# A change to a kernel

A Trainium2 kernel in raw Bass. Each change is traced through the code before it is run; then its result is given, and at the end why.

## The inputs

From the reference program:

~~~python
kernel_name = 'mk_seq_preln_d1_jaxref_r8_f6f91c'
~~~

The reference program's inputs, by name, type and shape:

~~~text
L0_attn_x: float32 [16, 256, 128]
L0_attn_Wd_q_w: float32 [128, 64]
L0_attn_Wd_q_b: float32 [64]
L0_attn_Wu_q_w: float32 [64, 128]
L0_attn_Wu_q_b: float32 [128]
L0_attn_Wq_r_w: float32 [64, 128]
L0_attn_Wq_r_b: float32 [128]
L0_attn_Wk_r_w: float32 [128, 128]
L0_attn_Wk_r_b: float32 [128]
L0_attn_Wd_kv_w: float32 [128, 64]
L0_attn_Wd_kv_b: float32 [64]
L0_attn_Wu_k_w: float32 [64, 128]
L0_attn_Wu_k_b: float32 [128]
L0_attn_Wu_v_w: float32 [64, 128]
L0_attn_Wu_v_b: float32 [128]
L0_attn_Wo_w: float32 [128, 128]
L0_attn_Wo_b: float32 [128]
L0_ffn_gate_w: float32 [128, 24]
L0_ffn_gate_b: float32 [24]
L0_ffn_w1: float32 [24, 128, 512]
L0_ffn_b1: float32 [24, 512]
L0_ffn_w2: float32 [24, 512, 128]
L0_ffn_b2: float32 [24, 128]
~~~

## The kernel

This version passes the check below. Parts that the changes do not touch are left out, as marked.

~~~python
from contextlib import ExitStack
import numpy as np
import concourse.bass as bass
from concourse import mybir
F32 = mybir.dt.float32
BF16 = mybir.dt.bfloat16
U32 = mybir.dt.uint32
I32 = mybir.dt.int32
ALU = mybir.AluOpType
ACT = mybir.ActivationFunctionType
AX = mybir.AxisListType
P = 128
NB, S, D = 16, 256, 128
H, HD = 16, 8
DQ = 64
NE, DF, TOPK = 24, 512, 2
FC = DF // P
QT = S // P
T = NB * S
NT = T // P
NG = 4
NQ = H // NG
NP = 3
QW = NG * HD
# ... lines 25 to 27 left out
REG = T + P
ROWW = D + 4
TILES = (TOPK * T + NE * (P - 1)) // P
UNROLL = 4
TILES = -(-TILES // UNROLL) * UNROLL
CHUNK = 4
PADT, PLAN = 2, 15
C_ID, C_TRI, C_ONE = 0, P, 2 * P
C_COS = 3 * P
C_SIN = C_COS + 2 * S
# ... lines 38 to 42 left out
W_D = 0
W_U = W_D + P
W_KR = W_U + 5 * P
W_O = W_KR + 2 * P
W_G = W_O + P
# ... lines 48 to 55 stand in the diff
    c = np.zeros((P, NCONST), np.float32)
    p = np.arange(P)
    c[:, C_ID:C_ID + P] = np.eye(P)
    c[:, C_TRI:C_TRI + P] = p[:, None] < p[None, :]
    c[:, C_ONE:C_ONE + P] = 1.0
    ids = np.arange(D // 2, dtype=np.float32)
    theta = (np.float32(10000.0) ** (np.float32(-2.0) * ids) / np.float32(D // 2)).astype(np.float32)
    angle = (np.arange(S, dtype=np.float32)[:, None] * theta[None, :]).astype(np.float32)
# ... lines 64 to 67 left out
    for i in range(2):
        c[:, C_COS + i * S:C_COS + (i + 1) * S] = cos
        c[:, C_SIN + i * S:C_SIN + (i + 1) * S] = sin
    c[:, C_EXP:C_EXP + NE] = np.arange(NE)
    c[:, C_BASE:C_BASE + NE] = np.arange(NE) * REG
    c[:, C_PART] = p
    c[:, C_PAD] = TOPK * T
    return c
# ... lines 76 to 82 stand in the diff
        def ps(name, shape):
            return ctx.enter_context(nc.psum_tensor(name, shape, F32))
        def sem(name):
            return ctx.enter_context(nc.semaphore(name))
        dispatched = nc.dram_tensor("dispatched", ((NE + 1) * REG, ROWW), F32, kind="Internal").ap()
        parts_out = nc.dram_tensor("parts_out", (2, NP, D * S), BF16, kind="Internal").ap()
        results = nc.dram_tensor("results", (TOPK * T, D), F32, kind="Internal").ap()
        x_all = sb("x_all", [P, NT, D])
# ... lines 91 to 109 stand in the diff
        turn1 = sb("turn1", [P, 2 * S])
        turn2 = sb("turn2", [P, 2 * S])
        qk = sb("qk", [P, 2 * S])
        rest = sb("rest", [P, 2 * S])
        qkp = sb("qkp", [P, 2, NP, S], BF16)
        vst = sb("vst", [P, QT, D])
        vm = [sb(f"vm{i}", [P, QT, NQ, NG * 2 * QW]) for i in range(2)]
        mx = [sb(f"mx{i}", [P, QT, NG]) for i in range(2)]
# ... lines 118 to 128 left out
        mv2 = sb("mv2", [P, QT, 2])
        ve2 = sb("ve2", [P, QT])
        rstd2 = sb("rstd2", [P, QT])
# ... lines 132 to 147 left out
        table = sb("table", [1, 2, P], I32)
        ends = sb("ends", [1, NE], I32)
        padt = sb("padt", [P, ROWW])
        gates = sb("gates", [P, NT, TOPK])
        gtmp = sb("gtmp", [P, 2, NT])
# ... lines 153 to 159 stand in the diff
        s2 = [ps(f"s2_{i}", [P, QT, S]) for i in range(2)]
        pv = [ps(f"pv{i}", [P, 2, S]) for i in range(2)]
        pa = ps("pa", [P, 512])
        pb = ps("pb", [P, 512])
        tps = [pa, pb]
        hps = s2
        yps = s1
        def own_columns(i, first):
            v = vm[i][:, :, :, :]
            return bass.AP(tensor=v.tensor, offset=v.offset + first,
                           ap=[v.ap[0], [NG * 2 * QW, QT * NQ], [2 * QW + HD, NG], [1, HD]])
# ... lines 171 to 178 stand in the diff
        sums_done, inv_st = sem("sums_done"), sem("inv_st")
        max_in = [sem(f"max_in{j}") for j in range(NQ)]
        part1_done, rest_done, part2_done, part3_done = sem("part1_done"), sem("rest_done"), sem("part2_done"), sem("part3_done")
        stored_parts, spread_in, neg_st = sem("stored_parts"), sem("spread_in"), sem("neg_st")
        s2_full, exp_done, pv_full, norm_st = sem("s2_full"), sem("exp_done"), sem("pv_full"), sem("norm_st")
        ln1_st, rstd1_st, xn_done, xb_done = sem("ln1_st"), sem("rstd1_st"), sem("xn_done"), sem("xb_done")
        xT_full, xT_done, ct_full, ct_done = sem("xT_full"), sem("xT_done"), sem("ct_full"), sem("ct_done")
        r1_full, r1_done, r2_full, r2_done = sem("r1_full"), sem("r1_done"), sem("r2_full"), sem("r2_done")
        turn_st, qk_full, qk_done = sem("turn_st"), sem("qk_full"), sem("qk_done")
        v_full, vst_done, v_done = sem("v_full"), sem("vst_done"), sem("v_done")
        wo_full, x2_done, ln2_st, rstd2_st, xn2_done = sem("wo_full"), sem("x2_done"), sem("ln2_st"), sem("rstd2_st"), sem("xn2_done")
# ... lines 190 to 196 stand in the diff
        tT_full, tT_done, ridx_done, w1_done = sem("tT_full"), sem("tT_done"), sem("ridx_done"), sem("w1_done")
        h_full, gelu_done, y_full, y_done = sem("h_full"), sem("gelu_done"), sem("y_full"), sem("y_done")
        back = [sem(f"back{i}") for i in range(NT // CHUNK)]
        weighed, summed, final, stored = sem("weighed"), sem("summed"), sem("final"), sem("stored")
        def wait(eng, s, value):
            if isinstance(value, int) and value <= 0:
                return
            eng.wait_ge(s, value)
        def known_count(eng, value):
            return value if isinstance(value, int) else eng.compute_val(value)
        def wait_apart(eng, s, value):
            if isinstance(value, int):
                wait(eng, s, value)
                return
            value = known_count(eng, value)
            eng.wait_ge(ld_c, 16)
            eng.wait_ge(s, value)
        def pipeline(eng, step):
            step(0, 0)
            step(1, 1)
            with eng.Fori(0, (NB - 4) // 2) as i:
                for odd in range(2):
                    step(i * 2 + (2 + odd), odd)
            for b in range(NB - 2, NB + 2):
                step(b, b % 2)
        def tile_pipeline(eng, step):
            turns = TILES // UNROLL
            for k in range(UNROLL):
                step(0, k)
            with eng.Fori(1, turns - 1) as turn:
                for k in range(UNROLL):
                    step(turn, k)
# ... lines 229 to 235 stand in the diff
                self.n = self.turn * UNROLL + self.slot
                self.pair = self.slot % 2
                self.real = not isinstance(self.n, int) or 0 <= self.n < TILES
        def expert_of(eng, tile):
            return eng.value_load(table[0:1, 0, bass.ds(tile.n, 1)], min_val=0, max_val=NE - 1)
        class Held:
            def __init__(self, b):
                known = isinstance(b, int)
                self.attend, self.lead, self.project = (not known or b + i < NB for i in range(3))
                self.route, self.send = (not known or 0 <= b - i < NB for i in (1, 2))
        def leading(b, s, q):
# ... lines 247 to 252 stand in the diff
            xv = x_in.rearrange("p (t d) -> p t d", t=NT)
            sp.dma_start(x_all[:, 0:2 * QT, :], xv[:, 0:2 * QT, :]).then_inc(ld_x0, 16)
            sp.dma_start(consts[:, :], c_in).then_inc(ld_c, 16)
            sp.dma_start(wts[:, :], w_in).then_inc(ld_w, 16)
            sp.dma_start(brow[:, :], r_in.partition_broadcast(P)).then_inc(ld_r, 16)
            sp.dma_start(x_all[:, 2 * QT:NT, :], xv[:, 2 * QT:NT, :]).then_inc(ld_x, 16)
            sp.dma_start(rows[:, :, :], rows_in.rearrange("p (t k) -> p t k", t=NT)).then_inc(ld_x, 16)
            w1v = w1_in.rearrange("p (e f) -> p e f", e=NE)
            w2v = w2_in.rearrange("p (e c d) -> p e c d", e=NE, c=FC)
            def spread_rows(m, s):
                done, read, scored = (known_count(sp, n) for n in ((m + 1), m * SPREAD, (m - 1) * H))
                stores = known_count(sp, (m + 1) * 16)
                wait(sp, part3_done, done)
# ... lines 266 to 272 left out
                for i in range(NP):
                    sp.dma_start(qrows[s][w * i:w * (i + 1), :, :],
                                 q[i][None, :].broadcast_to([NP, D * S])).then_inc(spread_in, 16)
                sp.dma_start(krows[s][0:KR, :, :],
                             k.rearrange("i f -> (i f)")[None, :].broadcast_to([NP, NP * D * S])).then_inc(spread_in, 16)
            def add_maxima(m, s, j):
                wait(sp, mt_done, m * NQ + (j + 1))
                sp.dma_start(qrows[s][KR:KR + NP, NG * j:NG * j + NG, :], mrow[j % 2][:, :]).then_inc(max_in[j], 16)
            def step(b, s):
                held = Held(b)
                for q in range(NQ):
                    if held.lead if q == NQ - 1 else held.attend:
# ... lines 285 to 297 stand in the diff
            sp.wait_ge(s2_full, NB * H)
            for e in range(0, free, 4):
# ... lines 300 to 309 stand in the diff
                t = Tile(turn, k, 0)
                if not t.real:
                    return
                first = sp.value_load(table[0:1, 1, bass.ds(t.n, 1)], min_val=0, max_val=NE * REG)
                wait(sp, tT_full, t.n - (UNROLL - 1))
                wait(sp, ridx_done, t.n - (UNROLL - 1))
                sp.dma_start(tin[t.slot][:, :], dispatched[bass.ds(first, P), :]).then_inc(tile_in[t.slot], 16)
            tile_pipeline(sp, step)
            for u in range(UNROLL):
                sp.wait_ge(tile_out[u], 16 * (TILES // UNROLL))
            sp.wait_ge(w1_done, TILES)
            rv = results.rearrange("(t p k) d -> p t (k d)", p=P, k=TOPK)
            for c in range(NT // CHUNK):
                sp.dma_start(chunk(c).rearrange("p t k d -> p t (k d)"), rv[:, c * CHUNK:(c + 1) * CHUNK, :]).then_inc(back[c], 16)
            ov = out.rearrange("p (t d) -> p t d", t=NT)
            for c in range(NT // CHUNK):
                sp.wait_ge(final, c + 1)
                sp.dma_start(ov[:, c * CHUNK:(c + 1) * CHUNK, :], x_all[:, c * CHUNK:(c + 1) * CHUNK, :]).then_inc(stored, 16)
            sp.wait_ge(stored, 16 * (NT // CHUNK))
        @block.tensor
        def _(pe):
            def pass1(m, s, h):
                if h == 0:
                    wait(pe, spread_in, (m + 1) * SPREAD)
                wait(pe, max_done, m * H + (h - 1))
                for t in range(QT):
                    mm = nc.tensor.matmul(s1[h % 2][:, t, :], qrows[s][0:KR, h, t * P:(t + 1) * P],
                                          krows[s][0:KR, h, :], start=True, stop=True)
                mm.then_inc(s1_full, 1)
# ... lines 339 to 345 left out
            def pass2(b, s, h):
                if h % NG == 0:
                    wait(pe, max_in[h // NG], (b + 1) * 16)
# ... lines 349 to 373 left out
            def rotary(b, turned, full):
                if turned:
                    wait(pe, r1_done, b + 1)
# ... lines 377 to 382 left out
            def plain(b):
                wait(pe, r2_done, b + 1)
# ... lines 385 to 418 left out
            def step(b, s):
                held = Held(b)
# ... lines 421 to 474 left out
            pe.wait_ge(ld_c, 16)
            pe.wait_ge(ld_w, 16)
            pe.wait_ge(set_v, 8)
            for m in range(2):
                x_turned(m)
# ... lines 480 to 489 stand in the diff
            pipeline(pe, step)
            pe.wait_ge(plan_st, PLAN)
            pe.wait_ge(rank_done, NB + 1)
            for i in range(2):
                mm = nc.tensor.transpose(pa[0:1, i * P:(i + 1) * P], place_[:, i:i + 1], ident)
            mm.then_inc(table_full, 1)
            pe.wait_ge(table_done, 1)
            pe.wait_ge(ld_w2, 80)
            def turn_tile(t):
                wait(pe, tile_in[t.slot], (t.turn + 1) * 16)
                wait(pe, tT_done, t.n - 1)
                nc.tensor.transpose(tps[t.pair][:, 0:P], tin[t.slot][:, 0:D], ident).then_inc(tT_full, 1)
            def hidden(t):
                wait(pe, tT_done, t.n + 1)
                wait(pe, w1_done, t.n + 1)
# ... lines 505 to 511 stand in the diff
                wait(pe, y_done, t.n - 1)
                for c in range(FC):
                    mm = nc.tensor.matmul(yps[t.pair][:, 0, 0:D], hT[t.pair][:, c, :],
                                          w2[:, bass.ds(e, 1), c, :].rearrange("p o d -> p (o d)"), start=(c == 0), stop=(c == FC - 1))
                mm.then_inc(y_full, 1)
            def tile_step(turn, k):
                after, now, before = Tile(turn, k, 1), Tile(turn, k, 0), Tile(turn, k, -1)
# ... lines 519 to 529 left out
        def _(act):
            def exponents(b, h):
                if h % NG == 0:
                    wait(act, pv_full, b * H + (h - NG))
# ... lines 534 to 556 left out
            def take_sums(b, s):
                wait(act, pv_full, (b + 1) * H)
                wait(act, norm_st, b)
                for j in range(NQ):
                    r = QW * (2 * (j % 2) + 1)
                    last = nc.scalar.copy(sums[QW * j:QW * (j + 1), :], pv[s][r:r + QW, j // 2, :])
                last.then_inc(sums_done, 1)
# ... lines 564 to 566 left out
            def step(b, s):
                held = Held(b)
# ... lines 569 to 589 left out
            act.wait_ge(ld_w, 16)
            for m in range(2):
                wait(act, vst_done, m)
                take_xT(m)
                take_ct(m)
                first_part(m)
# ... lines 596 to 601 stand in the diff
            def tile_step(turn, k):
                t = Tile(turn, k, 0)
                if not t.real:
                    return
                e = expert_of(act, t)
                wait(act, h_full, t.n + 1)
                wait(act, y_full, t.n - 1)
                for c in range(FC):
                    last = nc.scalar.activation(hT[t.pair][:, c, :], hps[t.pair][:, :, :].rearrange("p a s -> p (a s)")[:, c * P:(c + 1) * P],
                                                ACT.Gelu, bias=wts[:, bass.ds(e * FC + (W_B1 + c), 1)])
                last.then_inc(gelu_done, 1)
            tile_pipeline(act, tile_step)
        @block.vector
        def _(dve):
            def maximum(m, s, j, g):
                h = NG * j + g
                wait(dve, s1_full, m * H + (h + 1))
                nc.vector.tensor_reduce(mx[j % 2][:, :, g], s1[h % 2][:, :, :], AX.X, ALU.max).then_inc(max_done, 1)
            def split_maxima(m, s, j):
                n = m * NQ + j
                x, xp = mx[j % 2][:, :, :], mxp[j % 2]
                wait(dve, max_done, m * H + NG * (j + 1))
                wait(dve, mt_full, n - 1)
                nc.vector.tensor_copy(xp[:, :, 0, :], x).then_inc(split_st, 1)
                wait(dve, split_st, n * 3 + 1)
                nc.vector.tensor_tensor(xp[:, :, 1, :], x, xp[:, :, 0, :], ALU.subtract).then_inc(split_st, 1)
                nc.vector.tensor_tensor(mrest[:, :, :], x, xp[:, :, 0, :], ALU.subtract).then_inc(split_st, 1)
                wait(dve, split_st, n * 3 + 3)
                nc.vector.tensor_tensor(xp[:, :, 2, :], mrest[:, :, :], xp[:, :, 1, :], ALU.subtract).then_inc(split_done, 1)
            def stats(b, st, mv, done):
                for t in range(QT):
                    nc.vector.bn_stats(st[:, t, :], x_all[:, bass.ds(b * QT + t, 1), :].rearrange("p o d -> p (o d)")).then_inc(done, 1)
# ... lines 634 to 645 stand in the diff
                wait(dve, turn_st, b * 2)
                if free:
                    wait(dve, qk_done, b)
                nc.vector.tensor_tensor(turn[:, :], pb[:, :], consts[:, col:col + 2 * S], ALU.mult).then_inc(done, 1)
            def take_qk(b):
                wait(dve, qk_full, b + 1)
                wait(dve, turn_st, (b + 1) * 2)
                wait(dve, rest_done, b)
                nc.vector.tensor_tensor(qk[:, :], pb[:, :], turn1[:, :], ALU.add).then_inc(qk_done, 1)
            def take_values(b):
                wait(dve, v_full, b + 1)
                wait(dve, v_done, b)
                nc.vector.tensor_tensor(vst[:, :, :], pb[:, 0:S].rearrange("p (t d) -> p t d", t=QT),
                                        brow[:, None, R_V:R_V + P].broadcast_to([P, QT, D]), ALU.add).then_inc(vst_done, 1)
            def normalise_out(b, s):
# ... lines 661 to 664 left out
                for j in range(NQ):
                    o, r = slice(QW * j, QW * (j + 1)), 2 * QW * (j % 2)
                    last = nc.vector.tensor_tensor(outT[o, :], pv[s][r:r + QW, j // 2, :], sums[o, :], ALU.mult)
                last.then_inc(norm_st, 1)
            def take_out(b):
# ... lines 670 to 672 left out
                nc.vector.tensor_tensor(xs, pa[:, 0:S].rearrange("p (t d) -> p t d", t=QT), xs, ALU.add).then_inc(x2_done, 1)
                wait_apart(dve, x2_done, b + 1)
                stats(b, st2, mv2, ln2_st)
            def normalise_rows(b):
                wait(dve, rstd2_st, (b + 1) * 2)
                wait(dve, sent, b * (QT * TOPK * 16))
                for t in range(QT):
                    src = x_all[:, bass.ds(b * QT + t, 1), :].broadcast_to([P, TOPK, D])
                    last = nc.vector.tensor_scalar(pay[:, t, :, 0:D], src, mv2[:, t, 0:1], rstd2[:, t:t + 1],
                                                   ALU.subtract, ALU.mult)
                last.then_inc(xn2_done, 1)
            TOP = 8
            def choose(b):
                wait(dve, gate_full, b + 1)
                nc.vector.tensor_tensor(sc[:, :, :], pa[:, 0:QT * NE].rearrange("p (t e) -> p t e", t=QT),
                                        brow[:, None, R_G:R_G + NE].broadcast_to([P, QT, NE]), ALU.add).then_inc(sc_done, 1)
# ... lines 689 to 694 left out
                nc.vector.tensor_copy(top_all[:, bass.ds(b * QT, QT), :], top8[:, :, 0:TOPK]).then_inc(top_st, 1)
                wait(dve, top_st, b * TOP + 5)
                nc.vector.tensor_copy(argf[:, :, :], arg8[:, :, 0:TOPK]).then_inc(top_st, 1)
                wait(dve, top_st, b * TOP + 6)
                nc.vector.tensor_tensor(oh[:, :, :], argf[:, :, :].rearrange("p t k -> p (t k)")[:, :, None].broadcast_to([P, QT * TOPK, NE]),
                                        consts[:, None, C_EXP:C_EXP + NE].broadcast_to([P, QT * TOPK, NE]), ALU.is_equal).then_inc(top_st, 1)
# ... lines 701 to 703 left out
                nc.vector.tensor_tensor(chosen[:, :, :], ov[:, :, 0, :], ov[:, :, 1, :], ALU.add).then_inc(chosen_done, 1)
                nc.vector.engine_nop().then_inc(top_st, 1)
            POS = 3
            def place(b, s):
                wait(dve, rank_full, b + 1)
                wait(dve, rank_done, b + 1)
                nc.vector.tensor_tensor(rk[s][:, :, :], pa[:, 0:(QT + 1) * NE].rearrange("p (t e) -> p t e", e=NE),
                                        rk[1 - s][:, QT:QT + 1, :].broadcast_to([P, QT + 1, NE]), ALU.add).then_inc(rank_done, 1)
                wait(dve, rank_done, b + 2)
                nc.vector.tensor_tensor(ohrk[:, :, :].rearrange("p (t k) e -> p t k e", k=TOPK),
                                        oh[:, :, :].rearrange("p (t k) e -> p t k e", k=TOPK),
                                        rk[s][:, 0:QT, None, :].broadcast_to([P, QT, TOPK, NE]), ALU.mult).then_inc(pos_st, 1)
                wait(dve, pos_st, b * POS + 1)
                nc.vector.tensor_reduce(posf[:, :], ohrk[:, :, :], AX.X, ALU.add).then_inc(pos_st, 1)
                wait(dve, pos_st, b * POS + 2)
# ... lines 719 to 726 stand in the diff
                    if held.route and (q, g) == (3, 0):
                        normalise_rows(b - 1)
                    if held.project and (q, g) == (2, 3):
                        take_qk(b + 2)
                    if lead:
                        maximum(*leading(b, s, q), g)
                        if g == NG - 1:
                            split_maxima(*leading(b, s, q))
                    if held.project:
# ... lines 736 to 741 left out
                        elif (q, g) == (3, 0):
                            take_values(b + 2)
                    if held.send and (q, g) == (0, 3):
                        place(b - 2, s)
                    if held.route:
                        if (q, g) == (1, 0):
                            normalise_out(b - 1, 1 - s)
                        elif (q, g) == (2, 0):
# ... lines 750 to 762 stand in the diff
            nc.vector.tensor_copy(ident16[:, :], ident).then_inc(set_v, 1)
            nc.vector.tensor_copy(rk[1][:, QT, :], consts[:, C_BASE:C_BASE + NE]).then_inc(rank_done, 1)
            nc.vector.memset(pay[:, :, :, D:ROWW], 0.0).then_inc(set_v, 1)
            normalise_x(0)
            dve.wait_ge(ld_w, 16)
            for i in range(2):
                c = W_B + 1 + 3 * i
                nc.vector.tensor_scalar(biasqk[:, i, :], consts[:, C_COS:C_COS + S], wts[:, c + 1:c + 2], wts[:, c:c + 1],
                                        ALU.mult, ALU.add).then_inc(bias_st, 1)
            dve.wait_ge(bias_st, 2)
            for i in range(2):
# ... lines 774 to 804 stand in the diff
            link(nc.vector.tensor_copy(count[:, 1, :], counti[:, :]))
            link(nc.vector.tensor_tensor_scan(count[:, 2, :], consts[:, C_ONE:C_ONE + NE], count[:, 1, :], 0.0, ALU.mult, ALU.add))
            part = consts[:, C_PART:C_PART + 1]
            link(nc.vector.tensor_scalar(past[:, 0, :], count[:, 2, :], part, None, ALU.is_le))
            link(nc.vector.tensor_tensor(past[:, 1, :], past[:, 0, :], count[:, 1, :], ALU.mult))
            link(nc.vector.tensor_reduce(place_[:, 2:4], past[:, :, :], AX.X, ALU.add))
            link(nc.vector.tensor_scalar(place_[:, 0:1], place_[:, 2:3], float(NE - 1), None, ALU.min))
            link(nc.vector.tensor_tensor(place_[:, 3:4], part, place_[:, 3:4], ALU.subtract))
            link(nc.vector.tensor_scalar(place_[:, 2:3], place_[:, 2:3], float(REG), None, ALU.mult))
            link(nc.vector.scalar_tensor_tensor(place_[:, 1:2], place_[:, 3:4], float(P), place_[:, 2:3], ALU.mult, ALU.add))
            link(nc.vector.tensor_scalar(place_[:, 1:2], place_[:, 1:2], float(NE * REG), None, ALU.min))
# ... lines 816 to 824 stand in the diff
                nc.vector.tensor_copy(tT[t.pair][:, :], tps[t.pair][:, 0:P]).then_inc(tT_done, 1)
# ... lines 826 to 848 stand in the diff
            take_tile(t0)
            tile_pipeline(dve, tile_step)
            dve.wait_ge(gexp_done, 1)
            nc.vector.tensor_scalar(gtmp[:, 0, :], gtmp[:, 1, :], 1.0, None, ALU.add).then_inc(gate_st, 1)
            dve.wait_ge(gate_st, 2)
            nc.vector.reciprocal(gates[:, :, 0], gtmp[:, 0, :]).then_inc(gate_st, 1)
            dve.wait_ge(gate_st, 3)
            nc.vector.tensor_tensor(gates[:, :, 1], gtmp[:, 1, :], gates[:, :, 0], ALU.mult).then_inc(gate_st, 1)
            dve.wait_ge(gate_st, 4)
            for c in range(NT // CHUNK):
                dve.wait_ge(back[c], 16)
                y = chunk(c).rearrange("p t k d -> p (t k) d")
                g = gates[:, c * CHUNK:(c + 1) * CHUNK, :].rearrange("p t k -> p (t k)")[:, :, None]
                nc.vector.tensor_tensor(y, y, g.broadcast_to([P, CHUNK * TOPK, D]), ALU.mult).then_inc(weighed, 1)
                dve.wait_ge(weighed, c + 1)
# ... lines 864 to 874 stand in the diff
                nc.gpsimd.tensor_tensor(xs, xs, brow[:, None, R_O:R_O + D].broadcast_to([P, QT, D]), ALU.add).then_inc(xb_done, 1)
            def sum_turns(b):
                wait(pool, r1_done, b + 1)
                wait(pool, r2_done, b + 1)
                nc.gpsimd.tensor_tensor(turn1[:, :], turn1[:, :], turn2[:, :], ALU.add).then_inc(turn_st, 1)
                wait(pool, turn_st, b * 2 + 1)
                nc.gpsimd.tensor_tensor(turn1[:, :], turn1[:, :], biasqk[:, :, :].rearrange("p i s -> p (i s)"),
                                        ALU.add).then_inc(turn_st, 1)
            def leave(b):
                wait(pool, part1_done, b + 1)
                wait(pool, part3_done, b)
                nc.gpsimd.tensor_tensor(rest[:, :].rearrange("p (z s) -> p z s", z=2), qk[:, :].rearrange("p (z s) -> p z s", z=2),
                                        qkp[:, :, 0, :], ALU.subtract).then_inc(rest_done, 1)
            def third_part(b):
                wait(pool, part2_done, b + 1)
                nc.gpsimd.tensor_tensor(qkp[:, :, 2, :], rest[:, :].rearrange("p (z s) -> p z s", z=2),
                                        qkp[:, :, 1, :], ALU.subtract).then_inc(part3_done, 1)
            def give_values(b, s):
                wait(pool, vst_done, b + 1)
                wait_apart(pool, pv_full, (b - 1) * H)
                nc.gpsimd.tensor_copy(own_columns(s, 0),
                                      vst[:, :, :].rearrange("p t (j g d) -> p (t j) g d", j=NQ, g=NG)).then_inc(v_done, 1)
            def send(b, s):
                wait(pool, xn2_done, b + 1)
                nc.gpsimd.tensor_copy(pay[:, :, :, D].bitcast(U32),
                                      rows[:, bass.ds(b * QT, QT), :]).then_inc(idx_done, 1)
                wait(pool, idx_done, b + 1)
                wait_apart(pool, pos_st, (b + 1) * 3)
                for t in range(QT):
                    for k in range(TOPK):
                        n = t * TOPK + k
                        nc.gpsimd.indirect_dma_start(
                            dispatched, bass.IndirectOffsetOnAxis(ap=pos[:, n:n + 1], axis=0),
# ... lines 908 to 915 stand in the diff
                    give_values(b + 1, 1 - s)
                if held.project:
# ... lines 918 to 924 stand in the diff
            nc.gpsimd.memset(powers[:, 0, :], -0.5).then_inc(set_p, 1)
# ... lines 926 to 934 stand in the diff
            pool.wait_ge(bias_st, 4)
            for m in range(2):
                add_out_bias(m)
                sum_turns(m)
                leave(m)
# ... lines 940 to 945 stand in the diff
                t = Tile(turn, k, -1)
                if not t.real:
                    return
                wait_apart(pool, y_done, t.n + 1)
                nc.gpsimd.indirect_dma_start(results, bass.IndirectOffsetOnAxis(ap=ridx[t.slot][:, 0:1], axis=0),
                                             yo[t.slot][:, :], None, bounds_check=TOPK * T - 1,
                                             oob_is_err=False).then_inc(tile_out[t.slot], 16)
            tile_pipeline(pool, tile_step)
            for c in range(NT // CHUNK):
                pool.wait_ge(summed, c + 1)
                xs = x_all[:, c * CHUNK:(c + 1) * CHUNK, :]
                nc.gpsimd.tensor_tensor(xs, xs, chunk(c)[:, :, 0, :], ALU.add).then_inc(final, 1)
def kernel(**inputs):
# ... lines 959 to 968 left out
    upper = np.concatenate([heads(a["attn_Wu_q_w"]), heads(a["attn_Wq_r_w"]), heads(turned(a["attn_Wq_r_w"]))], 1)
    lower = np.concatenate([heads(a["attn_Wu_k_w"]), a["attn_Wu_v_w"]], 1)
    b1 = a["ffn_b1"].reshape(NE, FC, P).transpose(2, 0, 1).reshape(P, NE * FC)
    weights = np.concatenate([
        a["attn_Wd_q_w"], a["attn_Wd_kv_w"], np.pad(upper, ((0, DQ), (0, 0))), np.pad(lower, ((DQ, 0), (0, 0))),
        heads(a["attn_Wk_r_w"]), heads(turned(a["attn_Wk_r_w"])), a["attn_Wo_w"], a["ffn_gate_w"], b1,
# ... lines 975 to 984 stand in the diff
    aps = [nc.dram_tensor("in_" + k, v.shape, mybir.dt.from_np(v.dtype), kind="ExternalInput").ap() for k, v in arrays.items()]
    out = nc.dram_tensor("out", (P, NT * D), F32, kind="ExternalOutput").ap()
    build(nc, *aps, out)
    r = run_bass_kernel_spmd(nc, [{"in_" + k: v for k, v in arrays.items()}], core_ids=[0])
    got = r.results[0]["out"]
    return got.reshape(P, NT, D).transpose(1, 0, 2).reshape(NB, S, D)
~~~

## The check

Each version is built for the chip and then run in the instruction-level simulator with its race detector on. The run must end, and the outputs must be finite and agree with the reference within bounds. A version can fail by a data race, a semaphore race, a deadlock, NaN or inf, wrong values, a read of memory that it has not written, or a refusal by the build. The simulator fills memory that was never written with NaN and refuses most reads of bytes that still belong to an earlier tile.

## Change 1, to the kernel above

~~~diff
--- before.py
+++ after.py
@@ -48,8 +48,8 @@
 W_B1 = W_G + NE
 W_B = W_B1 + NE * FC
 NW = W_B + 7
-R_V, R_O, R_G, R_B2 = 0, P, 2 * P, 2 * P + NE
-NR = R_B2 + NE * D
+R_V, R_O, R_G = 0, P, 2 * P
+NR = R_G + NE
 def by_dimension():
     return np.arange(D).reshape(H, HD).T.reshape(-1)
 def shape_constants():
@@ -76,7 +76,7 @@
 def result_rows():
     p, t, k = np.ogrid[0:P, 0:NT, 0:TOPK]
     return (TOPK * (P * t + p) + k).astype(np.uint32).reshape(P, NT * TOPK)
-def build(nc, x_in, w_in, r_in, w1_in, w2_in, c_in, rows_in, out):
+def build(nc, x_in, w_in, r_in, b2_in, w1_in, w2_in, c_in, rows_in, out):
     with ExitStack() as ctx:
         def sb(name, shape, dt=F32):
             return ctx.enter_context(nc.sbuf_tensor(name, shape, dt))
@@ -91,19 +91,19 @@
         consts = sb("consts", [P, NCONST])
         wts = sb("wts", [P, NW])
         brow = sb("brow", [P, NR])
-        w1 = sb("w1", [P, NE, DF])
+        w1 = sb("w1", [P, NE, DF + D])
         w2 = sb("w2", [P, NE, FC, D])
         rows = sb("rows", [P, NT, TOPK], U32)
         top_all = sb("top_all", [P, NT, TOPK])
         tri16 = sb("tri16", [P, P], BF16)
         one16 = sb("one16", [P, P], BF16)
         ident16 = sb("ident16", [P, P], BF16)
-        powers = sb("powers", [P, 2, QT])
+        powers = sb("powers", [P, 2, NT])
         biasqk = sb("biasqk", [P, 2, S])
-        st1 = sb("st1", [P, QT, 6])
-        mv1 = sb("mv1", [P, QT, 2])
-        ve1 = sb("ve1", [P, QT])
-        rstd1 = sb("rstd1", [P, QT])
+        st1 = sb("st1", [P, NT, 6])
+        mv1 = sb("mv1", [P, NT, 2])
+        ve1 = sb("ve1", [P, NT])
+        rstd1 = sb("rstd1", [P, NT])
         xn = sb("xn", [P, QT, D])
         xnT = sb("xnT", [P, S])
         ct = sb("ct", [P, S])
@@ -153,7 +153,8 @@
         tin = [sb(f"tin{i}", [P, ROWW]) for i in range(UNROLL)]
         ridx = [sb(f"ridx{i}", [P, 1], U32) for i in range(UNROLL)]
         tT = [sb(f"tT{i}", [P, P]) for i in range(2)]
-        w1s = [sb(f"w1s{i}", [P, DF]) for i in range(2)]
+        w1s = [vm[i // 2][:, :, :, :].rearrange("p t j f -> p (t j f)")[:, i % 2 * (DF + D):(i % 2 + 1) * (DF + D)]
+               for i in range(UNROLL)]
         hT = [pr[i][:, :, 0, 0:P] for i in range(2)]
         yo = [sb(f"yo{i}", [P, D]) for i in range(UNROLL)]
         s1 = [ps(f"s1_{i}", [P, QT, S]) for i in range(2)]
@@ -171,8 +172,8 @@
         ident = consts[:, C_ID:C_ID + P]
         mturn = pa[0:NP * NG, 0:S]
         SPREAD = 16 * (NP + 1)
-        ld_x0, ld_c, ld_w, ld_x, ld_r, ld_w1, ld_w2 = (sem(n) for n in (
-            "ld_x0", "ld_c", "ld_w", "ld_x", "ld_r", "ld_w1", "ld_w2"))
+        ld_x0, ld_c, ld_w, ld_x, ld_r, ld_w1, ld_b2, ld_w2 = (sem(n) for n in (
+            "ld_x0", "ld_c", "ld_w", "ld_x", "ld_r", "ld_w1", "ld_b2", "ld_w2"))
         set_v, set_p, bias_st = sem("set_v"), sem("set_p"), sem("bias_st")
         s1_full, max_done, split_st, split_done = sem("s1_full"), sem("max_done"), sem("split_st"), sem("split_done")
         mt_full, mt_done = sem("mt_full"), sem("mt_done")
@@ -190,7 +191,7 @@
         x2T_full, x2T_done, gate_full, sc_done = sem("x2T_full"), sem("x2T_done"), sem("gate_full"), sem("sc_done")
         top_st, chosen_done, rank_full, rank_done = sem("top_st"), sem("chosen_done"), sem("rank_full"), sem("rank_done")
         pos_st, idx_done, sent = sem("pos_st"), sem("idx_done"), sem("sent")
-        plan_st, table_full, table_done, pads_out = sem("plan_st"), sem("table_full"), sem("table_done"), sem("pads_out")
+        plan_st, table_full, table_done, pads_out, ends_done = sem("plan_st"), sem("table_full"), sem("table_done"), sem("pads_out"), sem("ends_done")
         gate_st, gexp_done = sem("gate_st"), sem("gexp_done")
         tile_in = [sem(f"tile_in{i}") for i in range(UNROLL)]
         tile_out = [sem(f"tile_out{i}") for i in range(UNROLL)]
@@ -229,7 +230,8 @@
             for k in range(UNROLL + 1):
                 step(turns - 1 + k // UNROLL, k % UNROLL)
         def chunk(c):
-            return w1[:, 2 * c:2 * c + 2, :].rearrange("p a f -> p (a f)").rearrange("p (t k d) -> p t k d", t=CHUNK, k=TOPK)
+            n = CHUNK * TOPK * D
+            return w1[:, :, :].rearrange("p e f -> p (e f)")[:, c * n:(c + 1) * n].rearrange("p (t k d) -> p t k d", t=CHUNK, k=TOPK)
         class Tile:
             def __init__(self, turn, k, ahead):
                 self.turn, self.slot = turn + (k + ahead) // UNROLL, (k + ahead) % UNROLL
@@ -247,6 +249,12 @@
             return (b, s, q + 2) if q < 2 else (b + 1, 1 - s, q - 2)
         def turning(b, s, q):
             return (b, s, q + 1) if q < NQ - 1 else (b + 1, 1 - s, 0)
+        def pad(eng, first):
+            eng.wait_ge(ends_done, 1)
+            with eng.Fori(0, NE // 8) as i:
+                for k in range(4):
+                    end = eng.value_load(ends[0:1, bass.ds(i * 4 + (first + k), 1)], min_val=0, max_val=NE * REG - P)
+                    eng.dma_start(dispatched[bass.ds(end, P), :], padt[:, :]).then_inc(pads_out, 16)
         block = ctx.enter_context(nc.Block())
         @block.sync
         def _(sp):
@@ -285,13 +293,14 @@
                         add_maxima(*turning(b, s, q))
                 if not isinstance(b, int):
                     e = (b - 2) * (NE // (NB - 4))
-                    sp.dma_start(w1[:, bass.ds(e, NE // (NB - 4)), :], w1v[:, bass.ds(e, NE // (NB - 4)), :]).then_inc(ld_w1, 16)
+                    sp.dma_start(w1[:, bass.ds(e, NE // (NB - 4)), 0:DF], w1v[:, bass.ds(e, NE // (NB - 4)), :]).then_inc(ld_w1, 16)
                 if held.project:
                     spread_rows(b + 2, s)
             sp.wait_ge(neg_st, 1)
             spread_rows(0, 0)
             spread_rows(1, 1)
             add_maxima(0, 0, 0)
+            sp.dma_start(w1[:, :, DF:DF + D], b2_in.partition_broadcast(P).rearrange("p (e d) -> p e d", e=NE)).then_inc(ld_b2, 16)
             free = 2 * H * S // DF
             sp.dma_start(w2[:, free:NE, :, :], w2v[:, free:NE, :, :]).then_inc(ld_w2, 16)
             pipeline(sp, step)
@@ -300,10 +309,8 @@
                 sp.dma_start(w2[:, e:e + 4, :, :], w2v[:, e:e + 4, :, :]).then_inc(ld_w2, 16)
             sp.wait_ge(plan_st, PADT)
             sp.dma_start(dispatched[NE * REG:NE * REG + P, :], padt[:, :]).then_inc(pads_out, 16)
-            sp.wait_ge(table_done, 2)
-            with sp.Fori(0, NE) as e:
-                end = sp.value_load(ends[0:1, bass.ds(e, 1)], min_val=0, max_val=NE * REG - P)
-                sp.dma_start(dispatched[bass.ds(end, P), :], padt[:, :]).then_inc(pads_out, 16)
+            pad(sp, 0)
+            sp.wait_ge(table_done, 1)
             sp.wait_ge(pads_out, 16 * (NE + 1))
             sp.wait_ge(sent, QT * TOPK * 16 * NB)
             def step(turn, k):
@@ -480,10 +487,11 @@
                 compress(m)
                 rotary(m, 0, r1_full)
                 rotary(m, 1, r2_full)
+                if m == 1:
+                    for h in range(NG):
+                        pass1(0, 0, h)
                 plain(m)
                 values(m)
-            for h in range(NG):
-                pass1(0, 0, h)
             turn_max(0, 0, 0)
             for h in range(NG, 2 * NG):
                 pass1(0, 0, h)
@@ -505,7 +513,7 @@
                 wait(pe, gelu_done, t.n - 1)
                 for c in range(FC):
                     mm = nc.tensor.matmul(hps[t.pair][:, :, :].rearrange("p a s -> p (a s)")[:, c * P:(c + 1) * P],
-                                          w1s[t.pair][:, c * P:(c + 1) * P], tT[t.pair][:, :], start=True, stop=True)
+                                          w1s[t.slot][:, c * P:(c + 1) * P], tT[t.pair][:, :], start=True, stop=True)
                 mm.then_inc(h_full, 1)
             def result(t, e):
                 wait(pe, gelu_done, t.n + 1)
@@ -596,6 +604,8 @@
                 second_part(m)
             take_maxima(0, 0, 0)
             pipeline(act, step)
+            act.wait_ge(plan_st, PADT)
+            pad(act, NE // 2)
             act.wait_ge(gate_st, 1)
             nc.scalar.activation(gtmp[:, 1, :], gtmp[:, 0, :], ACT.Exp).then_inc(gexp_done, 1)
             act.wait_ge(table_done, 1)
@@ -634,12 +644,19 @@
                 wait_apart(dve, done, b * 2 * QT + QT)
                 for t in range(QT):
                     nc.vector.bn_aggr(mv[:, t, :], st[:, t, :]).then_inc(done, 1)
+            def stats_x(first, last, before):
+                for t in range(first, last):
+                    nc.vector.bn_stats(st1[:, t, :], x_all[:, t, :]).then_inc(ln1_st, 1)
+                dve.wait_ge(ln1_st, before + last - first)
+                for t in range(first, last):
+                    nc.vector.bn_aggr(mv1[:, t, :], st1[:, t, :]).then_inc(ln1_st, 1)
             def normalise_x(b):
-                wait(dve, rstd1_st, (b + 1) * 2)
+                dve.wait_ge(rstd1_st, 2 if isinstance(b, int) and b < 2 else 4)
                 wait(dve, xT_full, b)
                 for t in range(QT):
                     last = nc.vector.tensor_scalar(xn[:, t, :], x_all[:, bass.ds(b * QT + t, 1), :].rearrange("p o d -> p (o d)"),
-                                                   mv1[:, t, 0:1], rstd1[:, t:t + 1], ALU.subtract, ALU.mult)
+                                                   mv1[:, bass.ds(b * QT + t, 1), 0:1].rearrange("p o d -> p (o d)"),
+                                                   rstd1[:, bass.ds(b * QT + t, 1)], ALU.subtract, ALU.mult)
                 last.then_inc(xn_done, 1)
             def take_rotary(b, full, turn, col, done, free):
                 wait(dve, full, b + 1)
@@ -719,8 +736,6 @@
                 nc.vector.tensor_copy(pos[:, :], posf[:, :]).then_inc(pos_st, 1)
             def step(b, s):
                 held = Held(b)
-                if held.project:
-                    stats(b + 2, st1, mv1, ln1_st)
                 for h in range(H):
                     q, g = divmod(h, NG)
                     lead = held.attend if q < 2 else held.lead
@@ -750,13 +765,19 @@
                             take_out(b - 1)
                         elif (q, g) == (3, 3):
                             choose(b - 1)
+            links = [0]
+            def link(ins):
+                links[0] += 1
+                ins.then_inc(plan_st, 1)
+                dve.wait_ge(plan_st, links[0])
             for i in range(2):
                 nc.vector.memset(vm[i][:, :, :, :], 0.0).then_inc(set_v, 1)
             dve.wait_ge(set_v, 2)
             for i in range(2):
                 nc.vector.memset(own_columns(i, QW), 1.0).then_inc(set_v, 1)
             dve.wait_ge(ld_x0, 16)
-            stats(0, st1, mv1, ln1_st)
+            early = 2 * QT
+            stats_x(0, early, 0)
             dve.wait_ge(ld_c, 16)
             nc.vector.tensor_copy(tri16[:, :], consts[:, C_TRI:C_TRI + P]).then_inc(set_v, 1)
             nc.vector.tensor_copy(one16[:, :], consts[:, C_ONE:C_ONE + P]).then_inc(set_v, 1)
@@ -774,31 +795,33 @@
                 c = W_B + 1 + 3 * i
                 nc.vector.scalar_tensor_tensor(biasqk[:, i, :], consts[:, C_SIN:C_SIN + S], wts[:, c + 2:c + 3],
                                                biasqk[:, i, :], ALU.mult, ALU.add).then_inc(bias_st, 1)
-            stats(1, st1, mv1, ln1_st)
+            take_rotary(0, r1_full, turn1, C_COS, r1_done, True)
+            normalise_x(1)
+            take_rotary(0, r2_full, turn2, C_SIN, r2_done, False)
+            dve.wait_ge(ld_x, 32)
+            half = (early + NT) // 2
+            stats_x(early, half, 2 * early)
+            take_qk(0)
             dve.wait_ge(ld_r, 16)
-            for m in range(2):
-                take_rotary(m, r1_full, turn1, C_COS, r1_done, True)
-                if m == 0:
-                    normalise_x(1)
-                take_rotary(m, r2_full, turn2, C_SIN, r2_done, False)
-                take_qk(m)
-                take_values(m)
-            for j in range(2):
-                for g in range(NG):
-                    maximum(0, 0, j, g)
-                split_maxima(0, 0, j)
-            dve.wait_ge(ld_x, 32)
-            pipeline(dve, step)
-            links = [0]
-            def link(ins):
-                links[0] += 1
-                ins.then_inc(plan_st, 1)
-                dve.wait_ge(plan_st, links[0])
+            take_values(0)
+            stats_x(half, NT, 2 * half)
+            take_rotary(1, r1_full, turn1, C_COS, r1_done, True)
+            take_rotary(1, r2_full, turn2, C_SIN, r2_done, False)
+            for g in range(NG):
+                maximum(0, 0, 0, g)
+            split_maxima(0, 0, 0)
+            take_qk(1)
+            take_values(1)
+            for g in range(NG):
+                maximum(0, 0, 1, g)
+            split_maxima(0, 0, 1)
             link(nc.vector.memset(padt[:, :], 0.0))
             link(nc.vector.tensor_copy(padt[:, D:D + 1].bitcast(U32), consts[:, C_PAD:C_PAD + 1]))
             assert links[0] == PADT
+            pipeline(dve, step)
             after = rk[(NB - 1) % 2][:, QT, :]
             dve.wait_ge(rank_done, NB + 1)
+            nc.vector.tensor_copy(ends[:, :], after[0:1, :]).then_inc(ends_done, 1)
             link(nc.vector.tensor_tensor(count[:, 0, :], after, consts[:, C_BASE:C_BASE + NE], ALU.subtract))
             link(nc.vector.tensor_scalar(counti[:, :], count[:, 0, :], float(P - 1), None, ALU.add))
             link(nc.vector.tensor_scalar(counti[:, :], counti[:, :], 7, None, ALU.arith_shift_right))
@@ -816,9 +839,8 @@
             assert links[0] == PLAN
             dve.wait_ge(table_full, 1)
             nc.vector.tensor_copy(table[:, :, :].rearrange("p a s -> p (a s)"), pa[0:1, 0:2 * P]).then_inc(table_done, 1)
-            nc.vector.tensor_copy(ends[:, :], after[0:1, :]).then_inc(table_done, 1)
             nc.vector.tensor_tensor(gtmp[:, 0, :], top_all[:, :, 1], top_all[:, :, 0], ALU.subtract).then_inc(gate_st, 1)
-            dve.wait_ge(table_done, 2)
+            dve.wait_ge(table_done, 1)
             def take_tile(t):
                 wait(dve, tT_full, t.n + 1)
                 wait(dve, h_full, t.n - 1)
@@ -826,23 +848,20 @@
                 wait(dve, tile_out[t.slot], t.turn * 16)
                 nc.vector.tensor_copy(ridx[t.slot][:, :], tin[t.slot][:, D:D + 1].bitcast(U32)).then_inc(ridx_done, 1)
             def take_weights(t, e):
-                wait(dve, h_full, t.n - 1)
-                nc.vector.tensor_copy(w1s[t.pair][:, :], w1[:, bass.ds(e, 1), :].rearrange("p o f -> p (o f)")).then_inc(w1_done, 1)
-            def take_result(t, e):
+                wait(dve, y_done, t.n - (UNROLL - 1))
+                nc.vector.tensor_copy(w1s[t.slot], w1[:, bass.ds(e, 1), :].rearrange("p o f -> p (o f)")).then_inc(w1_done, 1)
+            def take_result(t):
                 wait(dve, y_full, t.n + 1)
                 wait(dve, tile_out[t.slot], t.turn * 16)
-                nc.vector.tensor_tensor(yo[t.slot][:, :], yps[t.pair][:, 0, 0:D], brow[:, bass.ds(e * D + R_B2, D)], ALU.add).then_inc(y_done, 1)
+                nc.vector.tensor_tensor(yo[t.slot][:, :], yps[t.pair][:, 0, 0:D], w1s[t.slot][:, DF:DF + D], ALU.add).then_inc(y_done, 1)
             def tile_step(turn, k):
                 after, before = Tile(turn, k, 1), Tile(turn, k, -1)
                 if after.real:
-                    ea = expert_of(dve, after)
+                    take_tile(after)
+                    take_weights(after, expert_of(dve, after))
                 if before.real:
-                    eb = expert_of(dve, before)
-                if after.real:
-                    take_tile(after)
-                    take_weights(after, ea)
-                if before.real:
-                    take_result(before, eb)
+                    take_result(before)
+            dve.wait_ge(ld_b2, 16)
             dve.wait_ge(ld_w1, 16 * (NB - 4))
             t0 = Tile(0, 0, 0)
             take_weights(t0, expert_of(dve, t0))
@@ -864,11 +883,17 @@
                 nc.vector.tensor_tensor(chunk(c)[:, :, 0, :], chunk(c)[:, :, 0, :], chunk(c)[:, :, 1, :], ALU.add).then_inc(summed, 1)
         @block.gpsimd
         def _(pool):
-            def deviation(b, mv, ve, rstd, stat, done):
-                wait(pool, stat, (b + 1) * 2 * QT)
-                nc.gpsimd.tensor_tensor(ve[:, :], mv[:, :, 1], powers[:, 1, :], ALU.add).then_inc(done, 1)
-                wait(pool, done, b * 2 + 1)
-                nc.gpsimd.tensor_tensor(rstd[:, :], ve[:, :], powers[:, 0, :], ALU.pow).then_inc(done, 1)
+            def deviation(mv, ve, rstd, done, before):
+                n = ve.shape[1]
+                nc.gpsimd.tensor_tensor(ve, mv, powers[:, 1, 0:n], ALU.add).then_inc(done, 1)
+                wait(pool, done, before + 1)
+                nc.gpsimd.tensor_tensor(rstd, ve, powers[:, 0, 0:n], ALU.pow).then_inc(done, 1)
+            def deviation_rows(b):
+                wait(pool, ln2_st, (b + 1) * 2 * QT)
+                deviation(mv2[:, :, 1], ve2[:, :], rstd2[:, :], rstd2_st, b * 2)
+            def deviation_x(first, last, before):
+                pool.wait_ge(ln1_st, 2 * last)
+                deviation(mv1[:, first:last, 1], ve1[:, first:last], rstd1[:, first:last], rstd1_st, before)
             def add_out_bias(b):
                 wait(pool, xn_done, b + 1)
                 xs = x_all[:, bass.ds(b * QT, QT), :]
@@ -908,8 +933,6 @@
                             pay[:, t, k, :], None).then_inc(sent, 16)
             def step(b, s):
                 held = Held(b)
-                if held.project:
-                    deviation(b + 2, mv1, ve1, rstd1, ln1_st, rstd1_st)
                 if held.send:
                     send(b - 2, s)
                 if held.lead:
@@ -918,7 +941,7 @@
                     add_out_bias(b + 2)
                     sum_turns(b + 2)
                 if held.route:
-                    deviation(b - 1, mv2, ve2, rstd2, ln2_st, rstd2_st)
+                    deviation_rows(b - 1)
                 if held.project:
                     leave(b + 2)
                     third_part(b + 2)
@@ -926,9 +949,8 @@
             nc.gpsimd.memset(powers[:, 1, :], EPS).then_inc(set_p, 1)
             pool.wait_ge(set_p, 2)
             pool.wait_ge(set_v, 8)
-            deviation(0, mv1, ve1, rstd1, ln1_st, rstd1_st)
-            deviation(1, mv1, ve1, rstd1, ln1_st, rstd1_st)
-            pool.wait_ge(rstd1_st, 4)
+            deviation_x(0, 2 * QT, 0)
+            pool.wait_ge(rstd1_st, 2)
             nc.gpsimd.memset(spread[64:96, :, 1, :, :].rearrange("p i h s -> p i (h s)"), -1.0).then_inc(neg_st, 1)
             pool.wait_ge(neg_st, 1)
             pool.wait_ge(ld_r, 16)
@@ -940,6 +962,7 @@
                 third_part(m)
                 if m == 0:
                     give_values(0, 0)
+                    deviation_x(2 * QT, NT, 2)
             pool.wait_ge(ld_x, 32)
             pipeline(pool, step)
             def tile_step(turn, k):
@@ -975,10 +998,10 @@
         col(np.concatenate([a["attn_Wd_q_b"], a["attn_Wd_kv_b"]])),
         col(heads(a["attn_Wu_q_b"])), col(heads(a["attn_Wq_r_b"])), col(heads(turned(a["attn_Wq_r_b"]))),
         col(heads(a["attn_Wu_k_b"])), col(heads(a["attn_Wk_r_b"])), col(heads(turned(a["attn_Wk_r_b"])))], 1)
-    bias_rows = np.concatenate([a["attn_Wu_v_b"], a["attn_Wo_b"], a["ffn_gate_b"], a["ffn_b2"].reshape(-1)])
+    bias_rows = np.concatenate([a["attn_Wu_v_b"], a["attn_Wo_b"], a["ffn_gate_b"]])
     w1 = a["ffn_w1"].transpose(1, 0, 2).reshape(P, NE * DF)
     w2 = a["ffn_w2"].reshape(NE, FC, P, D).transpose(2, 0, 1, 3).reshape(P, NE * FC * D)
-    arrays = {"x": x, "weights": weights, "bias_rows": bias_rows, "w1": w1, "w2": w2,
+    arrays = {"x": x, "weights": weights, "bias_rows": bias_rows, "second_bias": a["ffn_b2"].reshape(-1), "w1": w1, "w2": w2,
               "constants": shape_constants(), "rows": result_rows()}
     arrays = {k: np.ascontiguousarray(v) for k, v in arrays.items()}
     nc = bacc.Bacc("TRN2", target_bir_lowering=False, num_devices=1)
~~~

### Trace

1. Hunks in order, with no judgement yet.
- `R_B2` goes; `brow` loses 3072 columns; `build` gains `b2_in`; `w1` becomes [P, 24, 640].
- `powers`, `st1`, `mv1`, `ve1`, `rstd1` grow from QT=2 to NT=32.
- `w1s` becomes four views in `vm[0]`, `vm[1]`.
- Semaphores `ld_b2` and `ends_done` are new.
- `chunk` is recut over the flat `w1`; a helper `pad` is added.
- SP: w1 slices go to `0:DF`, b2 is loaded, and padding is split with ACT; `table_done` now ends at 1.
- PE: `pass1(0,0,0..3)` moves before `plain(1)`; `hidden` uses `w1s[t.slot]`.
- DVE: all LN1 statistics run up front; the prologue is reordered; `padt` links precede the pipeline; the `ends` copy is earlier; the tile step is recut.
- Pool: `deviation_x` and `deviation_rows` replace `deviation`.
- Host: `second_bias` is added.

2. Arguments and space. The array order is x, weights, bias_rows, second_bias, w1, w2, constants, rows. The signature is x_in, w_in, r_in, b2_in, w1_in, w2_in, c_in, rows_in, so they match. Bytes per partition: `w1` +12288, `brow` -12288, old `w1s` -4096, LN1 and powers buffers +720+240+120+120+240 = +1440. The net is -2656, so growth is no concern.

3. Does `w1s` fit in `vm`? QW = 32, so `vm[i]` holds 2·4·256 = 2048 floats. Views 0:640 and 640:1280 fit and are fp32. Could the first write, `take_weights(t0)`, overwrite `vm` while PE still reads it? DVE has run `normalise_out(15)` inside its pipeline (b=16, `held.route`). That reads `pv`, whose matmuls are the readers of `vm`. ACT's `take_sums` shows the full count, `wait(act, pv_full, (b + 1) * H)`, before `sums_done`. The DVE wait itself is in left-out lines, but `sums` is its operand. In addition `rank_done` NB+1 follows PE's rank matmul for batch 15, which PE issues later; the page on PSUM says matmuls complete in program order. The pool writes of `vm` precede those reads through `v_done`.

4. Reuse of the four slots. `take_weights(n)` now waits `y_done >= n-3`, so results 0..n-4 are finished. Tile 4 reuses slot 0 and waits for 1, which is `take_result(0)`. That followed `y_full` 1, which PE raises after `hidden(0)`. So both readers, the matmul and the bias add, are closed. Tile 87 waits for 84, the result of tile 83, in the same slot. Can DVE block itself? At step n, it handles tile n+1 and needs n-2; results up to n-2 were taken in earlier steps, giving n-1. No block.

5. The bias read `w1s[t.slot][:, DF:DF + D]` at `take_result(n)` is a same-engine read of a DVE write. `w1_done` n+1 is met by PE in `hidden`, and `y_full` n+1 returns to DVE, so completion is carried. The value is b2 of the right expert because the copy moves all 640 columns. TILES is 88, as 11240//128 = 87 is rounded up to 88.

6. Who writes `w1`? Twelve dynamic steps (b = 2..13) load experts 0,1 up to 22,23 into `0:DF`. DVE waits `16 * (NB - 4)` = 192. The b2 broadcast is [P, 24, 128] on both sides, and `dve.wait_ge(ld_b2, 16)` precedes the first copy. `chunk(c)` covers 1024 elements each, 8192 of 15360, and its loads follow `sp.wait_ge(w1_done, TILES)`. Whether something left out shares these bytes is not shown.

7. Statistics counts. `stats_x(0,4,0)`: wait 4, end at 8. `half` = 18; `stats_x(4,18,8)`: wait 22, end at 36. `stats_x(18,32,36)`: wait 50, end at 64. Pool waits 8 and then 64. `rstd1_st` goes 1, 2, then waits 3, then reaches 4. `normalise_x` waits 2 for batches 0 and 1 (tiles 0..3) and 4 afterwards. `wait_ge(ld_x, 32)` comes before tiles 4 and up are read. Does `add_out_bias` alter x before its statistics? For batch 0 or 1 it follows `xn_done`; for later ones all statistics precede `rstd1_st` 4. The values stay those of raw x.

8. Operands: `mv1[:, bass.ds(...), 0:1]` folds to [P,1], and `rstd1[:, bass.ds(...)]` is [P,1]. A pointer scalar at a register offset already appears as ACT's `bias=`; for VectorE the Trainium skill's scalar operand section allows [P,1] pointers at their own dtype and says nothing on register offsets. Small risk. Pool's adds and powers have [P,4] and [P,28] shapes with `powers` slices alike; `deviation_rows` has [P,2] and keeps waits `(b+1)*4` and `b*2+1`.

9. Prologue cycle search. DVE: rotary 0, `normalise_x(1)` (xT_full 1), rotary 0 second, stats, `take_qk(0)`, `take_values(0)`, stats. Pool needs r1_done and r2_done 1, then part1 and part2, then vst_done 1, then ln1_st 64; DVE reaches 64 without anything later from Pool. PE at m=1 passes rotary 1 and enters `pass1(0,0,0)`, waiting spread_in 64. SP's `spread_rows(0,0)` needs part3_done 1, given by Pool before `deviation_x`. `spread_rows(1,1)` is queued behind it and is not needed. `pass1` head 2 needs max_done 1: DVE, after `take_rotary(1, r2...)`, runs the four maxima before `take_qk(1)`. PE then does `plain(1)`, which `take_qk(1)` wants. `split_maxima(0,0,0)` waits nothing of mt_full (-1), and the second waits 0. Heads 4..7 follow `turn_max` on PE and meet the DVE maxima. No cycle.

10. Banks: `pass1` writes `s1`; `take_qk` and `take_values` read `pb`; `turn_max` still follows `values(1)` on PE and uses `pa`. Distinct tensors, one bank each. Could spread 1's increments meet the wait for 64? It now needs part3_done 2, which lies behind `pass1` on PE, so the order is tighter than before.

11. Padding. Three trips of four: SP takes 0..11, ACT 12..23. The total is 1+12+12 = 25 DMAs, 400, equal to `16 * (NE + 1)`. `padt` is finished at plan_st 2, waited for by both engines; `ends` by `ends_done`. The largest end is 23·4224 + 4096 = 101248 = NE·REG - P, in range. Each pad starts after its expert's last row, so it is disjoint from rows still being sent, and tile reads wait for pads_out 400 and sent. ACT is an HWDGE issuer, so its plain copy is legal.

12. `plan_st`: 2 links before the pipeline, 13 shown after, total 15 = PLAN. Every printed `table_done` wait is now 1, with one increment. ACT's `pad` comes before `gate_st` and depends only on DVE events that need nothing further from ACT.

13. Weighing. No printed access lacks an order and no count is off. The riskiest new access is `w1s` living in `vm`, closed within the tile loop by `wait(dve, y_done, t.n - (UNROLL - 1))` and at entry by the finished `pv` chain. The residue is left-out lines and the register-offset scalars. The forecast is a pass.

Verdict before the run: it passes the check (chance of passing: 84 in 100).

### Result

The version passed the check.

## Why change 1 passed

A near version failed with a data race:

~~~text
RaceCondition: Single-core race (core 0)
READ(table) without proper synchronization with prior op WRITE(table) which is DVE instruction #1118, but this READ is only synchronized with DVE instructions through #1104.
Prior Instruction I-4957 : DVE TensorCopy wait:S[table_full]>=1 out=[dt.int32@table_set:[[256, 1], [1, 256]]] in=[dt.float32@pa_set:[[512, 1], [1, 256]]]  update:S[table_done]++1
Current Instruction I-339 :  SP TensorLoad wait:S[sent]>=1024 out=[R[SP_tmp_load_table_338]] in=[dt.int32@table_set+128:[[256, 1], [1, 1]]] 
~~~

From that version to this one:

~~~diff
--- before.py
+++ after.py
@@ -311,4 +311,5 @@
             sp.dma_start(dispatched[NE * REG:NE * REG + P, :], padt[:, :]).then_inc(pads_out, 16)
             pad(sp, 0)
+            sp.wait_ge(table_done, 1)
             sp.wait_ge(pads_out, 16 * (NE + 1))
             sp.wait_ge(sent, QT * TOPK * 16 * NB)
~~~

The place most easily broken is SP's first read of `table`, `first = sp.value_load(table[0:1, 1, bass.ds(t.n, 1)], ...)`. Before change 1, `sp.wait_ge(table_done, 2)` stood ahead of the experts' pads and covered two DVE copies, `table` and `ends`. The change splits them: the `ends` copy now raises `ends_done`, which `pad` waits for, and only the `table` copy raises `table_done`. The pads, which never read `table`, no longer wait for its copy, but the tile loop still needs it. The line `sp.wait_ge(table_done, 1)` after `pad(sp, 0)` keeps that order.

The near version lacks exactly this line. Its message names the pair: I-4957, the DVE TensorCopy from `pa_set` into `table_set` that updates `table_done`, and I-339, SP's TensorLoad at `table_set+128`, the second row of `table`. That load carries `S[sent]>=1024`, the last wait before the loop (2·2·16·16). Neither `sent` nor `pads_out` says anything of the later DVE copy: SP was synchronised with DVE only through #1104, the write is #1118. #1104 is likely the `ends` copy.

The deciding rule comes from the overview page and the message: engines run in parallel, and a cross-engine read needs a semaphore that covers the write. With the line, one increment meets a wait for 1, after the copy completes.

On a chip. No chip run of this version is shown, and a pass in the simulator leaves that open.

The trace in hindsight. The forecast was right. No single step decided it: the sum of closed checks did, and the line on which the near version turns got only step 12's count, "Every printed `table_done` wait is now 1, with one increment". Step 12 never named SP's `value_load` of `table`, nor asked what `pads_out` and `sent` leave uncovered, so step 13's "No printed access lacks an order" was wider than the checks made. Recounted: 88 tiles, 192 for `ld_w1`, 64 for `ln1_st`, 400 for `pads_out`, 15 links, 101248 as largest end, -2656 bytes. Step 3 leaned on left-out lines for the `pv` waits; step 8 left register-offset scalars open, and the run settles that the build and simulator accept them.

To carry over. When one semaphore that counted two writes is split and its wait moved or lowered, list every later read of each buffer on each engine and find the wait that still covers it; waits on other events, here `pads_out` and `sent`, do not cover a later write by DVE.
